# A change to a kernel

A Trainium2 kernel in raw Bass. Each change is traced through the code before it is run; then its result is given, and at the end why.

## The inputs

From the reference program:

~~~python
kernel_name = 'mk_gnn_preln_d4_gnn_r16_9cd523'
~~~

The reference program's inputs, by name, type and shape:

~~~text
x: float32 [625, 512]
src: int32 [20000]
dst: int32 [20000]
edge_weight: float32 [20000]
node_vec1: float32 [625, 1]
L0_gnn_W_conv: float32 [512, 128]
L0_gnn_b_conv: float32 [128]
L0_gnn_W_lin: float32 [128, 512]
L0_gnn_b_lin: float32 [512]
L1_gnn_W_l: float32 [512, 512]
L1_gnn_W_r: float32 [512, 512]
L1_gnn_b: float32 [512]
L2_gnn_f_w1: float32 [64, 16]
L2_gnn_f_b1: float32 [16]
L2_gnn_f_w2: float32 [16, 16]
L2_gnn_f_b2: float32 [16]
L2_gnn_s1_w: float32 [4, 16, 512]
L2_gnn_s1_b: float32 [4, 512]
L2_gnn_b1_w: float32 [4, 16, 512]
L2_gnn_b1_b: float32 [4, 512]
L2_gnn_wq: float32 [4, 512, 512]
L2_gnn_bq: float32 [4, 512]
L2_gnn_wk: float32 [4, 512, 512]
L2_gnn_bk: float32 [4, 512]
L2_gnn_wv: float32 [4, 512, 512]
L2_gnn_bv: float32 [4, 512]
L2_gnn_wo: float32 [4, 512, 512]
L2_gnn_bo: float32 [4, 512]
L2_gnn_s2_w: float32 [4, 16, 512]
L2_gnn_s2_b: float32 [4, 512]
L2_gnn_b2_w: float32 [4, 16, 512]
L2_gnn_b2_b: float32 [4, 512]
L2_gnn_m_w1: float32 [4, 512, 512]
L2_gnn_m_b1: float32 [4, 512]
L2_gnn_m_w2: float32 [4, 512, 512]
L2_gnn_m_b2: float32 [4, 512]
L3_gnn_W_f: float32 [512, 4, 64]
L3_gnn_att_src_f: float32 [4, 64]
L3_gnn_att_dst_f: float32 [4, 64]
L3_gnn_bias_f: float32 [256]
L3_gnn_W_b: float32 [512, 4, 64]
L3_gnn_att_src_b: float32 [4, 64]
L3_gnn_att_dst_b: float32 [4, 64]
L3_gnn_bias_b: float32 [256]
L3_gnn_W_fuse: float32 [512, 512]
L3_gnn_b_fuse: float32 [512]
L3_gnn_bn_gamma: float32 [512]
L3_gnn_bn_beta: float32 [512]
~~~

## The kernel

This version passes the check below. Parts that the changes do not touch are left out, as marked.

~~~python
from contextlib import ExitStack
import numpy as np
import concourse.bass as bass
from concourse import mybir
F32 = mybir.dt.float32
F32R = mybir.dt.float32r
BF16 = mybir.dt.bfloat16
F16 = mybir.dt.float16
I32 = mybir.dt.int32
ALU = mybir.AluOpType
ACT = mybir.ActivationFunctionType
AX = mybir.AxisListType
P = 128
N = 625
NT = (N + P - 1) // P
NP = NT * P
TAIL = N - (NT - 1) * P
HALF = NP // 2
D = 512
KT = D // P
# ... lines 21 to 27 left out
BLOCKS = 4
HEADS = 4
DH = D // HEADS
L3H = 4
L3C = D // (2 * L3H)
# ... lines 33 to 36 left out
NOEDGE = -1e30
RING = 6
STAGE = 2
LAG = 3
PRE_BIG = ["src", "w", "base", "dst", "vec", "z1", "cond"] + [f"l0_{t}" for t in range(NT)]
MID_BIG = ["agg"] + [f"l1_{t}" for t in range(NT)]
def norm_order(ln):
    return [f"c{ln}_0", f"c{ln}_1", f"t{ln}_0", f"c{ln}_2", f"t{ln}_1", f"c{ln}_3", f"t{ln}_2",
            f"c{ln}_4", f"t{ln}_3", f"t{ln}_4"]
def attention_order():
    steps = []
    for k in range(HEADS * NT + LAG):
        if k < HEADS * NT:
            steps.append(("S", k))
        kk = k - LAG
        if kk >= NT and kk % NT == 0:
            steps.append(("PV", kk // NT - 1))
        if kk >= 0:
            steps.append(("T", kk))
# ... lines 56 to 61 stand in the diff
L3_BIG = ([f"l3_{t}" for t in range(NT)] + [f"mt{t}" for t in range(NT)] + ["as"]
          + [f"am{j}" for j in range(NJ)] + ["vt"]
          + ["vb0"] + sum([[f"vb{j + 1}", f"va{j}"] if j < NJ - 1 else [f"va{j}"] for j in range(NJ)], [])
          + [f"x{k}" for k in range(KT)] + [f"f{o}" for o in range(KT)])
PRE_ROW = ["brow", "deg"] + [f"h{t}" for t in range(NT)] + [f"o{t}" for t in range(NT)]
MID_ROW = [f"z{t}" for t in range(NT)] + sum([[f"r{t}", f"a{t}"] for t in range(NT)], [])
BLOCK_ROW = [f"wo{t}" for t in range(NT)] + [f"m2_{t}" for t in range(NT)]
L3_ROW = [f"H{t}" for t in range(NT)] + [f"P{j}" for j in range(NJ)] + [f"y{t}" for t in range(NT)]
NBIG, NROW = 3, 2
BIG0 = {n: i for i, n in enumerate(PRE_BIG + MID_BIG)}
BIGB = len(BIG0)
BIGBLK = {n: BIGB + i for i, n in enumerate(BLOCK_BIG)}
BIG3 = {n: BIGB + BLOCKS * len(BLOCK_BIG) + i for i, n in enumerate(L3_BIG)}
ROW0 = {n: i for i, n in enumerate(PRE_ROW + MID_ROW)}
ROWB = len(ROW0)
ROWBLK = {n: ROWB + i for i, n in enumerate(BLOCK_ROW)}
ROW3 = {n: ROWB + BLOCKS * len(BLOCK_ROW) + i for i, n in enumerate(L3_ROW)}
assert len(BLOCK_BIG) % NBIG == 0 and len(BLOCK_ROW) % NROW == 0
Q_CONV, Q_LIN, Q_L, Q_R = 0, 1, 2, 2 + KT
RING_BLK = 2 + 2 * KT
PERBLK = 6 * KT
VECS = 3 * BLOCKS * KT + 4 * KT + 1
RING_L3 = RING_BLK + BLOCKS * PERBLK
S_COND = RING_BLK
S_BLK = S_COND + 4
S_PERBLK = PERBLK + 4
S_L3 = S_BLK + BLOCKS * S_PERBLK
assert PERBLK % RING == 0 and S_PERBLK % STAGE == 0
WQ, WK, WV, WO, W1, W2 = (KT * i for i in range(6))
LN_L1, LN_IN, LN_BLK = NT, 2 * NT, 3 * NT
LN_L3 = LN_BLK + NT + BLOCKS * 2 * NT
XN_L3 = LN_BLK + BLOCKS * 2 * NT
def wide(ap640):
    return ap640.rearrange("p (h n) -> p h n", h=2)
def build(nc, a, out):
    ctx = ExitStack()
    with ctx:
# ... lines 99 to 110 left out
        raw = sb("raw", [P, STAGE, D], F32)
        condw = sb("condw", [P, 4, D], F32R)
        condT = sb("condT", [P, NP], F32R)
        bias = sb("bias", [P, 3, D], F32)
# ... lines 115 to 151 left out
        bqk = cols[:, 0:3 * BLOCKS * KT].rearrange("p (i n) -> p i n", i=3)
# ... lines 153 to 156 left out
        yT = arena3[:, 0:2 * KT * NP].rearrange("p (s k n) -> p s k n", s=2, k=KT)
        pT = arena3[:, :].rearrange("p (s k n) -> p s k n", s=2, k=NT)
        qT = arena1[:, 0:2 * HEADS * NP].rearrange("p (s k n) -> p s k n", s=2, k=HEADS)
        kT = arena1[:, 2 * HEADS * NP:4 * HEADS * NP].rearrange("p (s k n) -> p s k n", s=2, k=HEADS)
# ... lines 161 to 172 left out
        rbuf = acc[:, 4 * NP:6 * NP].rearrange("p (b n) -> p b n", b=2)
# ... lines 174 to 190 left out
        def bwide(u):
            return big[u % NBIG][:, :, 0:HALF]
        def bflat(u):
            return big[u % NBIG][:, :, :].rearrange("p h n -> p (h n)")[:, 0:NP]
        def brow(u):
            return row[u % NROW][:, :]
        big_full = sem("big_full")
        big_read = sem("big_read")
        row_full = sem("row_full")
        row_read = sem("row_read")
        raw_ld = [sem(f"raw_ld{i}") for i in range(STAGE)]
        split_done = sem("split_done")
# ... lines 203 to 238 left out
        rstd_up = sem("rstd_up")
        xn_up = sem("xn_up")
        z_up = sem("z_up")
        y1_up = sem("y1_up")
        yhi_up = sem("yhi_up")
# ... lines 244 to 246 left out
        xb_up = sem("xb_up")
# ... lines 248 to 263 left out
        hhi_up = sem("hhi_up")
        hlo_up = sem("hlo_up")
        shi_up = sem("shi_up")
# ... lines 267 to 288 left out
        def ld_count(n):
            dmas = {S_COND + i: 5 for i in range(4)}
            for b in range(BLOCKS):
                dmas |= {S_BLK + b * S_PERBLK + PERBLK + i: 5 for i in range(4)}
            return sum(16 * dmas.get(i, 1) for i in range(n % STAGE, n + 1, STAGE))
        LD_PERBLK = ld_count(S_BLK + S_PERBLK) - ld_count(S_BLK)
        def ringpart(m):
            return ringw[:, m % RING, 0, :], ringw[:, m % RING, 1, :]
        def wait_apart(eng, semaphore, value):
            eng.wait_ge(semaphore, value)
            if not isinstance(value, int):
                eng.nop(nofuse=True)
        block = ctx.enter_context(nc.Block())
        def item_used(eng, n):
            j, st = divmod(n, NT)
            if st < NT - 1:
# ... lines 305 to 324 stand in the diff
                    g.wait_ge(e_up, j * (NT - 1) + st + 1)
                else:
                    g.wait_ge(big_read, BIG3[f"va{j}"] + 1)
                m = mask[:, st, :] if j < L3H else maskT[:, st, :]
                g.tensor_tensor(ebuf[n % 3], ebuf[n % 3], m, ALU.add).then_inc(em_up, 1)
            for o in range(KT):
                g.wait_ge(bn_up, 3 * o + 3)
# ... lines 332 to 348 stand in the diff
                act.wait_ge(em_up, n + 1)
                act.activation(ebuf[n % 3], ebuf[n % 3], ACT.Exp, bias=l3s[:, 4, st, j:j + 1]).then_inc(p_up, 1)
            for k in range(KT):
                act.wait_ge(big_full, BIG3[f"x{k}"] + 1)
                act.activation(combT[:, 0, k, :], bflat(BIG3[f"x{k}"]), ACT.Identity, bias=l3col[:, 0, k:k + 1]).then_inc(comb_hi_up, 1)
            for o in range(KT):
                act.wait_ge(sh_up, 3 * o + 3)
                act.activation(fT[:, o, :], fT[:, o, :], ACT.Relu, bias=bnc[:, 3, o:o + 1], scale=bnc[:, 2, o:o + 1]).then_inc(fn_up, 1)
        def pe_l3(pe, turn_norm):
# ... lines 358 to 360 left out
            for t in range(NT):
                u = BIG3[f"mt{t}"]
                free_big(pe, u)
                for st in range(NT):
                    ins = pe.transpose(bflat(u)[:, st * P:(st + 1) * P], mask[:, st, t * P:(t + 1) * P], ident[:, :])
                ins.then_inc(big_full, 1)
            pe.wait_ge(split_done, S_L3 + KT)
            for t in range(NT):
                u = ROW3[f"H{t}"]
# ... lines 370 to 376 left out
                ins.then_inc(row_full, 1)
# ... lines 378 to 400 left out
            for n in range(NJ * NT):
# ... lines 402 to 409 left out
                ins.then_inc(*((p_used, 1) if st < NT - 1 else (row_full, 1)))
# ... lines 411 to 414 left out
            for k in range(KT):
                u = BIG3[f"x{k}"]
                free_big(pe, u)
                pe.wait_ge(row_read, ROW3[f"P{NJ - 1}"] + 1)
# ... lines 419 to 421 left out
            for o in range(KT):
# ... lines 423 to 425 left out
                pe.wait_ge(split_done, S_L3 + KT + o + 1)
                wide_mm(pe, u, sum([parts(wcol(RING_L3 + KT + o, k), both(combT, k)) for k in range(KT)], [])).then_inc(big_full, 1)
            pe.wait_ge(fn_up, KT)
            for t in range(NT):
# ... lines 430 to 433 left out
                ins.then_inc(row_full, 1)
        def dve_l3(dve, tile_stats, relu_norm, step):
# ... lines 436 to 500 left out
            for n in range(NJ * NT):
# ... lines 502 to 510 left out
                ins = dve.scalar_tensor_tensor(wide(ebuf[n % 3]), bwide(u), l3s[:, 3, st, j:j + 1], wide(vbrow[j % 2]), ALU.add, ALU.max)
# ... lines 512 to 515 left out
            for k in range(KT):
                dve.wait_ge(comb_hi_up, k + 1)
                dve.scalar_tensor_tensor(combT[:, 1, k, :], bflat(BIG3[f"x{k}"]), l3col[:, 0, k:k + 1], f32(combT[:, 0, k, :]),
                                         ALU.add, ALU.subtract).then_inc(big_read, 1)
            for o in range(KT):
                u = BIG3[f"f{o}"]
                dve.wait_ge(big_full, u + 1)
                dve.tensor_scalar(wide(fT[:, o, :]), bwide(u), l3col[:, 1, o:o + 1], None, ALU.add).then_inc(big_read, 1)
# ... lines 524 to 534 left out
                dve.tensor_tensor(bnc[:, 3, o:o + 1], l3col[:, 3, o:o + 1], bnc[:, 3, o:o + 1], ALU.subtract).then_inc(sh_up, 1)
            for t in range(NT):
                u = ROW3[f"y{t}"]
                dve.wait_ge(row_full, u + 1)
                dve.tensor_tensor(x[:, t, :], x[:, t, :], brow(u), ALU.add).then_inc(row_read, 1)
        def finish(sp):
            for t in range(NT):
                sp.wait_ge(row_read, ROW3[f"y{t}"] + 1)
                rows = TAIL if t == NT - 1 else P
                sp.dma_start(out[t * P:t * P + rows, :], x[0:rows, t, :]).then_inc(stored, 16)
            sp.wait_ge(stored, 16 * NT)
        @block.sync
        def _(sp):
            sp.wait_ge(e_clear, 2)
            full = (NG - 1) * GROUP
            for i, lst in enumerate((a["src"], a["dst"], a["edge_weight"])):
                to = edge[:, i, :] if i == 2 else edge[:, i, :].bitcast(I32)
                sp.dma_start(to[0:NG - 1, :], lst[0:full].rearrange("(g e) -> g e", e=GROUP)).then_inc(e_ld, 16)
                sp.dma_start(to[NG - 1:NG, 0:ELAST], lst[full:E].rearrange("(o e) -> o e", o=1)).then_inc(e_ld, 16)
# ... lines 554 to 559 left out
            def stage(n, src, it=0):
                if n >= STAGE:
                    sp.wait_ge(split_done, n - STAGE + 1 + it * S_PERBLK)
                to = raw[:, n % STAGE, :]
                if len(src.shape) == 3:
                    to = to.rearrange("p (k c) -> p k c", k=src.shape[1])
                sp.dma_start(to, src).then_inc(raw_ld[n % STAGE], 16)
            def stage_cond(n, w, b, it=0):
                sp.wait_ge(split_done, n - STAGE + 1 + it * S_PERBLK)
                for i in range(4):
                    sp.dma_start(raw[32 * i:32 * i + C16, n % STAGE, :], w).then_inc(raw_ld[n % STAGE], 16)
                sp.dma_start(raw[C16:P:32, n % STAGE, :], b.unsqueeze(0).broadcast_to([4, D])).then_inc(raw_ld[n % STAGE], 16)
# ... lines 572 to 575 left out
            by_col = {WQ: a["L2_gnn_wq"], WK: a["L2_gnn_wk"], W1: a["L2_gnn_m_w1"]}
            by_row = {WV: a["L2_gnn_wv"], WO: a["L2_gnn_wo"], W2: a["L2_gnn_m_w2"]}
# ... lines 578 to 583 left out
            with sp.Fori(0, BLOCKS) as it:
                for i, (w, b) in enumerate(conds):
                    stage_cond(S_COND + i, w[it], b[it], it)
                for q in (WQ, WK, WV, WO, W1, W2):
                    for i in range(KT):
                        src = columns(by_col[q][it], i) if q in by_col else by_row[q][it][i * P:(i + 1) * P, :]
                        stage(S_BLK + q + i, src, it)
            for i, (w, b) in enumerate(conds):
                stage_cond(S_L3 - 4 + i, w[BLOCKS - 1], b[BLOCKS - 1])
            for i, w in enumerate((a["L3_gnn_W_f"], a["L3_gnn_W_b"])):
                for j in range(2):
                    stage(S_L3 + 2 * i + j, w[2 * j * P:2 * (j + 1) * P].rearrange("(k p) h c -> p k (h c)", p=P))
# ... lines 596 to 631 stand in the diff
                for k in range(HEADS * NT):
# ... lines 633 to 660 stand in the diff
            def step(ins):
                own[0] += 1
                ins.then_inc(gstep, 1)
                g.wait_ge(gstep, own[0])
            step(g.memset(ident[:, :], 0.0))
            g.affine_select(out=ident[:, :], in_=ident[:, :], compare_op=ALU.not_equal, fill=1.0, base=0,
                            pattern=[[-1, P]], channel_multiplier=1).then_inc(const0, 1)
            g.memset(ones[:, :], 1.0).then_inc(const0, 1)
            step(g.memset(half[:, :], -0.5))
            g.iota(iota16[:, :], [[1, NP]], base=0, channel_multiplier=0,
                   allow_small_or_imprecise_dtypes=True).then_inc(const0, 1)
            step(g.memset(fcol[:, :], 0.0))
# ... lines 673 to 678 left out
            step(g.memset(f_w2[:, :], 0.0))
            v0 = 0
            for b in ("bq", "bk", "m_b1"):
                g.dma_start(vec[v0:v0 + BLOCKS * KT, :], a["L2_gnn_" + b].rearrange("b (k p) -> (b k) p", p=P)).then_inc(vec_ld, 16)
# ... lines 683 to 699 left out
                g.affine_select(out=fcol[:, 2:3], in_=fcol[:, 2:3], compare_op=ALU.not_equal, fill=1.0,
                                base=-(32 * i + C16), pattern=[[0, 1]], channel_multiplier=1).then_inc(cb_one, 1)
            g.dma_start(bias[:, 0, :], a["L0_gnn_b_lin"].partition_broadcast(P)).then_inc(col_ld, 16)
            g.dma_start(bias[:, 1, :], a["L1_gnn_b"].partition_broadcast(P)).then_inc(col_ld, 16)
            def rstd_of(i, slot):
                wait_apart(g, aggr_up, i + 1)
# ... lines 706 to 722 stand in the diff
                    if lo == 32:
                        ins.then_inc(clo1_up, 1)
                        g.wait_ge(clo1_up, nth + 1 + it * 4)
                ins.then_inc(split_done, 1)
                g.wait_ge(split_done, n + 1 + it * S_PERBLK)
# ... lines 728 to 734 stand in the diff
                with g.Fori(0, NG // 2) as gi:
                    for b in range(2):
                        gr = gi * 2 + b
                        c = kp * NG + gr + 1
                        hot = hot_dst[:, b, :, 0:WIN]
                        g.wait_ge(hot_dst_up, c)
                        for i in range(3):
                            ins = g.tensor_tensor(
                                hot_dst[:, b, :, (i + 1) * WIN:(i + 2) * WIN], hot,
                                w_part[:, i, :, bass.ds(gr, 1)].broadcast_to([P, CH, WIN]), ALU.mult)
                        ins.then_inc(hot_w_up, 1)
            g.wait_ge(w_up, 3)
            g.tensor_tensor(degs[:, 2, :], degs[:, 1, :], half[:, :], ALU.pow).then_inc(dpow_up, 1)
            for t in range(NT):
                g.wait_ge(xn_up, t + 1)
                g.wait_ge(row_read, ROW0["brow"] + 1)
# ... lines 751 to 788 stand in the diff
                        act.activation(pT[:, 0, :, (k % NT) * P:(k % NT + 1) * P], bflat(u).rearrange("p (k n) -> p k n", k=NT),
                                       ACT.Copy).then_inc(phi_up, 1)
                    else:
# ... lines 792 to 803 stand in the diff
            act.activation(mask[0:C16, 2, :], mask[0:C16, 1, :], ACT.Sigmoid).then_inc(sig_done, 1)
            def turned_relu(u, i, t):
                act.wait_ge(big_full, u + 1)
                act.activation(yT[:, 0, :, t * P:(t + 1) * P], bflat(u)[:, 0:D].rearrange("p (k n) -> p k n", k=KT),
# ... lines 808 to 813 stand in the diff
            act.wait_ge(dinv_up, 1)
            for t in range(NT):
                act.wait_ge(row_full, ROW0[f"h{t}"] + 1)
# ... lines 817 to 824 stand in the diff
            act.activation(mask[:, :, :], mask[:, :, :], ACT.Ln).then_inc(ln_up, 1)
            for t in range(NT):
# ... lines 827 to 838 stand in the diff
                    ins = pe.matmul(big[u % NBIG][:, h, 0:HALF], l, r[:, h * HALF:(h + 1) * HALF],
                                    start=(i == 0), stop=(i == len(terms) - 1))
            return ins
        def row_mm(pe, to, terms):
            for i, (l, r) in enumerate(terms):
                ins = pe.matmul(to, l, r, start=(i == 0), stop=(i == len(terms) - 1))
# ... lines 845 to 847 left out
        def free_big(pe, u, it=0):
            if u >= NBIG:
                pe.wait_ge(big_read, u - NBIG + 1 + it)
        def free_row(pe, u, it=0):
            if u >= NROW:
                pe.wait_ge(row_read, u - NROW + 1 + it)
        def turn(pe, u, src, n):
            for k in range(n):
                ins = pe.transpose(bflat(u)[:, k * P:(k + 1) * P], src[:, k * P:(k + 1) * P], ident[:, :])
            return ins
        def wcol(m, k):
            return [w[:, k * P:(k + 1) * P] for w in ringpart(m)]
# ... lines 860 to 863 left out
        def pe_l2(pe):
            pe.wait_ge(condT_up, 2)
            with pe.Fori(0, BLOCKS) as it:
                nb, nr, ns = it * len(BLOCK_BIG), it * len(BLOCK_ROW), it * S_PERBLK
                def cond(ln, t):
                    u = BIGBLK[f"c{ln}_{t}"]
                    free_big(pe, u, nb)
                    if t == 0:
                        pe.wait_ge(split_done, S_COND + 2 * ln + 2 + ns)
# ... lines 873 to 875 left out
                def turn_y(ln, t):
                    u = BIGBLK[f"t{ln}_{t}"]
                    free_big(pe, u, nb)
                    pe.wait_ge(big_read, BIGBLK[f"c{ln}_{t}"] + nb + 1)
# ... lines 880 to 882 left out
                pe.wait_ge(big_read, BIGBLK["t0_4"] + nb + 1)
                for i in range(2):
                    for h in range(HEADS):
# ... lines 886 to 888 left out
                        pe.wait_ge(split_done, S_BLK + q + 1 + ns)
                        wide_mm(pe, u, sum([parts(wcol(RING_BLK + q, k), both(yT, k)) for k in range(KT)], [])).then_inc(big_full, 1)
                pe.wait_ge(split_done, S_BLK + WV + KT + ns)
                for t in range(NT):
                    u = BIGBLK[f"v{t}"]
                    free_big(pe, u, nb)
                    row_mm(pe, big[u % NBIG][:, 0, :], sum([parts(tile_of(yT, k, t), ringpart(RING_BLK + WV + k)) for k in range(KT)], [])).then_inc(big_full, 1)
                for what, k in ATT:
                    u = BIGBLK[f"{what}{k}"]
                    free_big(pe, u, nb)
                    if what == "S":
                        h, t = k // NT, k % NT
                        pe.wait_ge(big_read, BIGBLK[f"k{h}"] + nb + 1)
                        wide_mm(pe, u, parts(tile_of(qT, h, t), both(kT, h))).then_inc(big_full, 1)
                    elif what == "T":
                        pe.wait_ge(pn_up, it * HEADS * NT + k + 1)
                        turn(pe, u, pbuf[:, k % 4, :], NT).then_inc(big_full, 1)
                    else:
                        pe.wait_ge(big_read, BIGBLK[f"T{k * NT + NT - 1}"] + nb + 1)
                        pe.wait_ge(vlo_up, (it + 1) * NT)
                        wide_mm(pe, u, sum([parts([vrow[:, s, st, k * DH:(k + 1) * DH] for s in range(2)], both(pT, st))
                                            for st in range(NT)], [])).then_inc(big_full, 1)
                pe.wait_ge(big_read, BIGBLK["PV3"] + nb + 1)
                pe.wait_ge(split_done, S_BLK + WO + KT + ns)
                def out_row(t):
# ... lines 914 to 920 stand in the diff
                        rows += 1
                    (cond if n[0] == "c" else turn_y)(1, int(n[3]))
                pe.wait_ge(big_read, BIGBLK["t1_4"] + nb + 1)
                for o in range(KT):
                    u = BIGBLK[f"m{o}"]
                    free_big(pe, u, nb)
                    pe.wait_ge(split_done, S_BLK + W1 + o + 1 + ns)
                    wide_mm(pe, u, sum([parts(wcol(RING_BLK + W1 + o, k), both(yT, k)) for k in range(KT)], [])).then_inc(big_full, 1)
                pe.wait_ge(hlo_up, (it + 1) * KT)
                pe.wait_ge(split_done, S_BLK + W2 + KT + ns)
                for t in range(NT):
                    u = ROWBLK[f"m2_{t}"]
                    free_row(pe, u, nr)
                    row_mm(pe, brow(u)[:, :], sum([parts(tile_of(kT, k, t), ringpart(RING_BLK + W2 + k)) for k in range(KT)], [])).then_inc(row_full, 1)
        @block.tensor
        def _(pe):
# ... lines 937 to 954 left out
            pe.transpose(bflat(u)[:, 0:VECS], vec[:, :], ident[0:VECS, 0:VECS]).then_inc(big_full, 1)
# ... lines 956 to 966 left out
            def turn_norm(u, i, t):
                free_big(pe, u)
                pe.wait_ge(xn_up, i + 1)
# ... lines 970 to 975 left out
            with pe.Fori(0, passes + 1) as kp:
                with pe.Fori(0, NG // 2) as gi:
                    for b in range(2):
                        c = kp * NG + gi * 2 + b + 1
                        to = bflat(b)
# ... lines 981 to 994 left out
            pe.wait_ge(split_done, Q_LIN + 1)
            row_mm(pe, brow(ROW0["brow"])[:, :], parts([bc_hl[:, 0, :], bc_hl[:, 1, :]], ringpart(Q_LIN))).then_inc(row_full, 1)
            pe.wait_ge(diag_up, NT)
            to = brow(ROW0["deg"])
# ... lines 999 to 1003 left out
            ins.then_inc(row_full, 1)
            for t in range(NT):
                u = ROW0[f"h{t}"]
                free_row(pe, u)
                row_mm(pe, brow(u)[:, 0:P], sum([parts(tile_of(yT, k, t), wcol(Q_CONV, k)) for k in range(KT)], [])).then_inc(row_full, 1)
# ... lines 1009 to 1011 left out
            pe.wait_ge(row_read, ROW0["h4"] + 1)
            wide_mm(pe, u, sum([parts(both(h0, st), both(adj, st)) for st in range(NT)], [])).then_inc(big_full, 1)
# ... lines 1014 to 1021 left out
            for t in range(NT):
# ... lines 1023 to 1025 left out
                row_mm(pe, brow(u)[:, :], sum([parts(tile_of(yT, k, t), ringpart(Q_L + k)) for k in range(KT)], [])).then_inc(row_full, 1)
            pe.wait_ge(split_done, Q_R + KT)
            pe.wait_ge(clo_up, NT)
            for t in range(NT):
                u = ROW0[f"r{t}"]
                free_row(pe, u)
                row_mm(pe, brow(u)[:, :], sum([parts(tile_of(yT, k, t), ringpart(Q_R + k)) for k in range(KT)], [])).then_inc(row_full, 1)
                u = ROW0[f"a{t}"]
                pe.wait_ge(row_read, ROW0["z4"] + 1)
                free_row(pe, u)
                row_mm(pe, brow(u)[:, :], sum([parts(tile_of(adj, st, t), both(vrow, st)) for st in range(NT)], [])).then_inc(row_full, 1)
            pe_l2(pe)
            pe_l3(pe, turn_norm)
        def dve_l2(dve, tile_stats, normalise, f32):
            for t in range(NT):
# ... lines 1041 to 1043 left out
                dve.wait_ge(xn_up, LN_IN + t + 1)
# ... lines 1045 to 1047 left out
            with dve.Fori(0, BLOCKS) as it:
                nb, nr = it * len(BLOCK_BIG), it * len(BLOCK_ROW)
                def scaled(ln, t):
# ... lines 1051 to 1053 left out
                    dve.wait_ge(big_full, u + nb + 1)
                    dve.wait_ge(xn_up, i + 1)
                    if t >= 2:
                        dve.wait_ge(big_full, BIGBLK[f"t{ln}_{t - 2}"] + nb + 1)
                    dve.scalar_tensor_tensor(ybuf[:, t % 2, :], big[u % NBIG][:, 0, :], 1.0, xn[:, t % 2, :],
                                             ALU.add, ALU.mult).then_inc(y1_up, 1)
                    dve.wait_ge(y1_up, it * 2 * NT + ln * NT + t + 1)
                    dve.tensor_tensor(ybuf[:, t % 2, :], big[u % NBIG][:, 1, :], ybuf[:, t % 2, :], ALU.add).then_inc(big_read, 1)
                def turned_rest(ln, t):
                    u = BIGBLK[f"t{ln}_{t}"]
                    dve.wait_ge(yhi_up, 2 * NT + it * 2 * NT + ln * NT + t + 1)
                    dve.tensor_tensor(yT[:, 1, :, t * P:(t + 1) * P], bflat(u)[:, 0:D].rearrange("p (k n) -> p k n", k=KT),
                                      f32(yT[:, 0, :, t * P:(t + 1) * P]), ALU.subtract).then_inc(big_read, 1)
                def residual(name, t, xb, i, slot):
                    u = ROWBLK[f"{name}{t}"]
                    dve.wait_ge(row_full, u + nr + 1)
                    dve.wait_ge(xb_up, xb)
                    dve.tensor_tensor(z[:, t, :], brow(u)[:, :], z[:, t, :], ALU.add).then_inc(row_read, 1)
                    dve.wait_ge(row_read, u + nr + 1)
# ... lines 1073 to 1075 left out
                for i, to in enumerate((qT, kT)):
                    for h in range(HEADS):
                        u = BIGBLK["qk"[i] + str(h)]
                        dve.wait_ge(qkhi_up, it * 2 * HEADS + i * HEADS + h + 1)
                        dve.scalar_tensor_tensor(wide(to[:, 1, h, :]), bwide(u), bqk[:, i, bass.ds(it * KT + h, 1)],
                                                 wide(f32(to[:, 0, h, :])), ALU.add, ALU.subtract).then_inc(big_read, 1)
                for t in range(NT):
                    u = BIGBLK[f"v{t}"]
                    dve.wait_ge(bias_ld, 48 * it + 48)
                    dve.wait_ge(big_full, u + nb + 1)
                    if t >= 2:
                        dve.wait_ge(vlo_up, it * NT + t - 1)
                    dve.tensor_tensor(vbuf[:, t % 2, :], big[u % NBIG][:, 0, :], bias[:, 0, :], ALU.add).then_inc(big_read, 1)
                heads = it * HEADS * NT
                for what, k in ATT + [("last", 0)]:
                    if what == "S":
                        u = BIGBLK[f"S{k}"]
                        t = k % NT
                        if k >= 4:
                            dve.wait_ge(big_full, BIGBLK[f"T{k - 4}"] + nb + 1)
                        wait_apart(dve, big_full, u + nb + 1)
                        dve.tensor_tensor_reduce(wide(pbuf[:, k % 4, :]), bwide(u), wide(mask[:, t, :]), 1.0, -3e38,
                                                 ALU.add, ALU.max, smax[:, k:k + 1]).then_inc(big_read, 1)
                        dve.wait_ge(big_read, u + nb + 1)
                        dve.tensor_scalar(nsmax[:, k:k + 1], smax[:, k:k + 1], -DH ** -0.5, None, ALU.mult).then_inc(nb_up, 1)
                    if what == "S" and k >= 1 or (what, k) == ("T", HEADS * NT - LAG):
                        j = k - 1 if what == "S" else HEADS * NT - 1
                        dve.wait_ge(exp_up, heads + j + 1)
                        dve.reciprocal(rden[:, j:j + 1], den[:, j:j + 1]).then_inc(rden_up, 1)
                    if what == "T":
                        u, t = BIGBLK[f"T{k}"], k % NT
                        dve.wait_ge(phi_up, heads + k + 1)
                        dve.tensor_tensor(pT[:, 1, :, t * P:(t + 1) * P], bflat(u).rearrange("p (k n) -> p k n", k=NT),
                                          f32(pT[:, 0, :, t * P:(t + 1) * P]), ALU.subtract).then_inc(big_read, 1)
                    elif what == "PV":
                        u = BIGBLK[f"PV{k}"]
                        dve.wait_ge(ohi_up, it * HEADS + k + 1)
                        dve.tensor_tensor(wide(qT[:, 1, k, :]), bwide(u), wide(f32(qT[:, 0, k, :])), ALU.subtract).then_inc(big_read, 1)
                xb = NT + it * 2 * NT + 1
                done = 0
                for n in norm_order(1):
                    while done < NT and n[0] == "c" and done < int(n[3]) + 2:
# ... lines 1118 to 1130 stand in the diff
                dve.tensor_tensor(x[:, t, :], x[:, t, :], z[:, t, :], ALU.add).then_inc(x_up, 1)
        @block.vector
        def _(dve):
            own = [0]
            def step(ins):
                own[0] += 1
                ins.then_inc(dstep, 1)
                dve.wait_ge(dstep, own[0])
            def f32(ap):
                return ap.bitcast(F32)
# ... lines 1141 to 1146 left out
            step(dve.tensor_copy(edge[0:NG, 3, :], edge[0:NG, 0, :].bitcast(I32)))
            step(dve.tensor_copy(edge[0:NG, 4, :], edge[0:NG, 1, :].bitcast(I32)))
            step(dve.tensor_reduce(mnmx[0:NG, 0:1], edge[0:NG, 4, :], AX.X, ALU.min))
            step(dve.tensor_reduce(mnmx[0:NG, 1:2], edge[0:NG, 4, :], AX.X, ALU.max))
            step(dve.tensor_tensor(mnmx[0:NG, 2:3], mnmx[0:NG, 1:2], mnmx[0:NG, 0:1], ALU.subtract))
# ... lines 1152 to 1154 left out
            for name, to in (("src", src_col), ("w", w_col)):
                dve.wait_ge(big_full, BIG0[name] + 1)
                dve.tensor_copy(to[:, :, :], bflat(BIG0[name])[:, 0:CH * NG].rearrange("p (j g) -> p j g", j=CH)).then_inc(big_read, 1)
# ... lines 1158 to 1160 left out
            dve.tensor_reduce(span[:, 0:1], bflat(u)[:, NG:2 * NG], AX.X, ALU.max).then_inc(big_read, 1)
            u = BIG0["dst"]
            dve.wait_ge(big_full, u + 1)
            dve.tensor_tensor(dst_rel[:, :, :], bflat(u)[:, 0:CH * NG].rearrange("p (j g) -> p j g", j=CH),
                              base_f[:, :].unsqueeze(1).broadcast_to([P, CH, NG]), ALU.subtract).then_inc(big_read, 1)
# ... lines 1166 to 1178 left out
            dve.tensor_copy(cols[:, :], bflat(u)[:, 0:VECS]).then_inc(big_read, 1)
# ... lines 1180 to 1197 left out
            dve.tensor_scalar(wide(z1), big[u % NBIG][0:C16, :, 0:HALF], fcol[0:C16, 3:4], None, ALU.add).then_inc(big_read, 1)
# ... lines 1199 to 1204 left out
            dve.tensor_scalar(wide(ct), bwide(u), fcol[:, 2:3], None, ALU.add).then_inc(big_read, 1)
# ... lines 1206 to 1208 left out
            dve.tensor_tensor(condT[64:P, :], ct[64:P], f32(condT[64:P, :]), ALU.subtract).then_inc(condT_up, 1)
# ... lines 1210 to 1213 left out
            def normalise(i, ixn, slot, src, t):
                dve.wait_ge(rstd_up, i + 1)
                dve.tensor_scalar(xn[:, t % 2, :], src, mv[:, slot, 0:1], rstd[:, slot:slot + 1],
                                  ALU.subtract, ALU.mult).then_inc(xn_up, 1)
            def turned_rest(u, i, t):
                dve.wait_ge(yhi_up, i + 1)
                dve.scalar_tensor_tensor(yT[:, 1, :, t * P:(t + 1) * P], bflat(u)[:, 0:D].rearrange("p (k n) -> p k n", k=KT),
                                         0.0, f32(yT[:, 0, :, t * P:(t + 1) * P]), ALU.max, ALU.subtract).then_inc(big_read, 1)
# ... lines 1222 to 1364 left out
~~~

## The check

Each version is built for the chip and then run in the instruction-level simulator with its race detector on. The run must end, and the outputs must be finite and agree with the reference within bounds. A version can fail by a data race, a semaphore race, a deadlock, NaN or inf, wrong values, a read of memory that it has not written, or a refusal by the build. The simulator fills memory that was never written with NaN and refuses most reads of bytes that still belong to an earlier tile.

## Change 1, to the kernel above

~~~diff
--- before.py
+++ after.py
@@ -56,6 +56,10 @@
     steps.append(("PV", HEADS - 1))
     return steps
 ATT = attention_order()
+ATT_ACT = sum([[e for e in step if e[0] != "S"] + [e for e in step if e[0] == "S"] for step in [
+    ATT[i:j] for i, j in zip([i for i, e in enumerate(ATT) if e[0] == "S"],
+                             [i for i, e in enumerate(ATT) if e[0] == "S"][1:] + [len(ATT)])]], [])
+IN_HEADS = (4, 6, 8, 10)
 BLOCK_BIG = (norm_order(0) + [f"q{h}" for h in range(HEADS)] + [f"k{h}" for h in range(HEADS)]
              + [f"v{t}" for t in range(NT)] + [f"{a}{b}" for a, b in ATT] + norm_order(1)
              + [f"m{o}" for o in range(KT)])
@@ -305,20 +309,17 @@
                 eng.wait_ge(p_used, j * (NT - 1) + st + 1)
             else:
                 eng.wait_ge(row_full, ROW3[f"P{j}"] + 1)
-        def pool_l3(g, rstd_of, split):
+        def pool_l3(g, rstd_of, rest):
             def item(i):
-                split(S_L3 + i, ringpart(RING_L3 + i))
-            g.wait_ge(row_full, ROWB + BLOCKS * len(BLOCK_ROW))
+                rest(S_L3 + i, ringpart(RING_L3 + i))
             item(2)
             for t in range(NT):
                 rstd_of(LN_L3 + t, t)
             item(3)
+            g.wait_ge(row_full, ROWB + BLOCKS * len(BLOCK_ROW))
             g.memset(Hx[:, :, :, L3C:L3C + 1], 1.0).then_inc(one_up, 1)
-            item(KT)
-            item(KT + 1)
-            g.wait_ge(row_full, ROW3["H4"] + 1)
-            item(KT + 2)
-            item(KT + 3)
+            for i in range(KT):
+                item(KT + i)
             for n in range(NJ * NT):
                 j, st = divmod(n, NT)
                 if st < NT - 1:
@@ -332,17 +333,23 @@
                 g.tensor_scalar(bnc[:, 0, o:o + 1], mv3[:, o, 1:2], EPS, 1.0, ALU.add, ALU.mult).then_inc(bn_eps_up, 1)
                 g.wait_ge(bn_eps_up, o + 1)
                 g.tensor_tensor(bnc[:, 1, o:o + 1], bnc[:, 0, o:o + 1], half[:, 0:1], ALU.pow).then_inc(bn_rstd_up, 1)
-        def act_l3(act, turned_relu):
+        def act_l3(act, high, turned_relu):
+            def item(i):
+                high(S_L3 + i, ringpart(RING_L3 + i)[0])
             act.wait_ge(row_read, ROWB + BLOCKS * len(BLOCK_ROW))
             for i, n in enumerate(("L3_gnn_att_src_", "L3_gnn_att_dst_")):
                 for d in range(2):
                     act.dma_start(bias[:, i, d * L3H * L3C:(d + 1) * L3H * L3C],
                                   a[n + "fb"[d]].rearrange("h c -> (h c)").partition_broadcast(P)).then_inc(bias_ld, 16)
             for t in range(NT):
+                if t < 4:
+                    item(2 + t)
                 turned_relu(BIG3[f"l3_{t}"], 0, t)
             for t in range(NT):
                 act.wait_ge(row_full, ROW3[f"H{t}"] + 1)
                 act.activation(Hx[:, t, :, 0:L3C], brow(ROW3[f"H{t}"]).rearrange("p (j c) -> p j c", j=NJ), ACT.Copy).then_inc(hx_up, 1)
+            item(6)
+            item(7)
             act.wait_ge(as_up, 2)
             for n in range(NJ * NT):
                 j, st = divmod(n, NT)
@@ -596,36 +603,30 @@
             for i in range(KT):
                 stage(S_L3 + KT + i, columns(a["L3_gnn_W_fuse"], i))
             finish(sp)
-        def pool_l2(g, rstd_of, split, split_cond):
+        def pool_l2(g, rstd_of, rest, rest_cond):
             for i in range(4):
-                split_cond(S_COND + i, i, i)
-            for t in range(NT):
-                rstd_of(LN_IN + t, t)
+                rest_cond(S_COND + i, i, i, behind=LN_IN + i - 1 if i else None)
+                rstd_of(LN_IN + i, i)
+            rstd_of(LN_IN + NT - 1, NT - 1)
             for i in range(2):
-                g.wait_ge(row_full, ROW0["z4"] + 1)
-                split(S_BLK + i, ringpart(RING_BLK + i))
+                rest(S_BLK + i, ringpart(RING_BLK + i))
             for t in range(NT):
                 rstd_of(LN_BLK + t, NT + t)
             with g.Fori(0, BLOCKS) as it:
-                nb, nr = it * len(BLOCK_BIG), it * len(BLOCK_ROW)
-                def quarters(q, first, last, used, v):
-                    g.wait_ge(used, v)
+                def rests(q, first, last):
                     for i in range(first, last):
-                        split(S_BLK + q + i, ringpart(RING_BLK + q + i), it)
-                quarters(WQ, 2, KT, row_full, ROWB + nr)
-                quarters(WK, 0, 2, row_full, ROWB + nr)
+                        rest(S_BLK + q + i, ringpart(RING_BLK + q + i), it)
+                def add_bias(ln, t, b):
+                    g.wait_ge(xn_up, LN_BLK + it * 2 * NT + ln * NT + t + 1)
+                    g.tensor_tensor(z[:, t, :], z[:, t, :], bias[:, b, :], ALU.add).then_inc(xb_up, 1)
+                rests(WQ, 2, KT)
+                rests(WK, 0, 2)
                 g.wait_ge(bias_ld, 48 * it + 48)
                 for t in range(NT):
-                    g.wait_ge(xn_up, LN_BLK + it * 2 * NT + t + 1)
-                    g.tensor_tensor(z[:, t, :], z[:, t, :], bias[:, 1, :], ALU.add).then_inc(xb_up, 1)
-                quarters(WK, 2, 3, big_full, BIGBLK["q0"] + nb + 1)
-                quarters(WK, 3, 4, big_full, BIGBLK["q1"] + nb + 1)
-                quarters(WV, 0, 1, big_full, BIGBLK["q2"] + nb + 1)
-                quarters(WV, 1, 2, big_full, BIGBLK["q3"] + nb + 1)
-                quarters(WV, 2, 3, big_full, BIGBLK["k0"] + nb + 1)
-                quarters(WV, 3, 4, big_full, BIGBLK["k1"] + nb + 1)
-                quarters(WO, 0, 1, big_full, BIGBLK["k2"] + nb + 1)
-                quarters(WO, 1, 2, big_full, BIGBLK["k3"] + nb + 1)
+                    add_bias(0, t, 1)
+                rests(WK, 2, KT)
+                rests(WV, 0, KT)
+                rests(WO, 0, 2)
                 for t in range(NT):
                     g.wait_ge(vhi_up, it * NT + t + 1)
                     g.tensor_tensor(vrow[:, 1, t, :], vbuf[:, t % 2, :], vrow[:, 0, t, :].bitcast(F32), ALU.subtract).then_inc(vlo_up, 1)
@@ -633,28 +634,25 @@
                     wait_apart(g, rden_up, it * HEADS * NT + k + 1)
                     g.tensor_scalar(pbuf[:, k % 4, :], pbuf[:, k % 4, :], rden[:, k:k + 1], flag[:, 1, k % NT:k % NT + 1],
                                     ALU.mult, ALU.mult).then_inc(pn_up, 1)
-                    if k in (4, 6, 8, 10):
-                        i = (k - 4) // 2
-                        quarters(WO if i < 2 else W1, (i + 2) % KT, (i + 2) % KT + 1, big_full, BIGBLK["v4"] + nb + 1)
+                    if k in IN_HEADS:
+                        i = IN_HEADS.index(k)
+                        rests(WO if i < 2 else W1, (i + 2) % KT, (i + 2) % KT + 1)
                 for t in range(NT):
                     rstd_of(LN_BLK + it * 2 * NT + NT + t, t)
-                quarters(W1, 2, 4, row_full, ROWBLK["wo4"] + nr + 1)
+                rests(W1, 2, KT)
                 for t in range(NT):
-                    g.wait_ge(xn_up, LN_BLK + it * 2 * NT + NT + t + 1)
-                    g.tensor_tensor(z[:, t, :], z[:, t, :], bias[:, 2, :], ALU.add).then_inc(xb_up, 1)
-                quarters(W2, 0, 2, row_full, ROWBLK["wo4"] + nr + 1)
-                for o in range(KT):
-                    g.wait_ge(hhi_up, it * KT + o + 1)
-                    g.tensor_tensor(kT[:, 1, o, :], rbuf[:, o % 2, :], kT[:, 0, o, :].bitcast(F32), ALU.subtract).then_inc(hlo_up, 1)
-                    if o < 2:
-                        quarters(W2, 2 + o, 3 + o, big_full, BIGBLK[f"m{o}"] + nb + 1)
+                    add_bias(1, t, 2)
+                    if t in (1, 2):
+                        rests(W2, t - 1, t)
+                rests(W2, 2, KT)
                 for i in range(4):
-                    split_cond(S_BLK + PERBLK + i, i, 4 + i, it)
-                    rstd_of(LN_BLK + (it + 1) * 2 * NT + i, NT + i)
+                    tile = LN_BLK + (it + 1) * 2 * NT + i
+                    rest_cond(S_BLK + PERBLK + i, i, 4 + i, it, behind=tile - 2 if i >= 2 else None)
+                    if i >= 1:
+                        rstd_of(tile - 1, NT + i - 1)
                 for i in range(2):
-                    g.wait_ge(big_full, BIGBLK["m3"] + nb + 1)
-                    split(S_BLK + S_PERBLK + i, ringpart(RING_BLK + i), it)
-                rstd_of(LN_BLK + (it + 1) * 2 * NT + NT - 1, 2 * NT - 1)
+                    rest(S_BLK + S_PERBLK + i, ringpart(RING_BLK + i), it)
+                    rstd_of(LN_BLK + (it + 1) * 2 * NT + 3 + i, NT + 3 + i)
         @block.gpsimd
         def _(g):
             own = [0]
@@ -706,17 +704,16 @@
                 g.tensor_scalar(veps[:, slot:slot + 1], mv[:, slot, 1:2], EPS, 1.0, ALU.add, ALU.mult).then_inc(eps_up, 1)
                 g.wait_ge(eps_up, i + 1)
                 g.tensor_tensor(rstd[:, slot:slot + 1], veps[:, slot:slot + 1], half[:, 0:1], ALU.pow).then_inc(rstd_up, 1)
-            def split(n, to, it=0):
-                r = raw[:, n % STAGE, :]
-                wait_apart(g, raw_ld[n % STAGE], ld_count(n) + it * LD_PERBLK)
-                g.tensor_copy(to[0], r).then_inc(shi_up, 1)
+            def rest(n, to, it=0):
                 g.wait_ge(shi_up, n + 1 + it * S_PERBLK)
-                g.tensor_tensor(to[1], r, to[0].bitcast(F32), ALU.subtract).then_inc(split_done, 1)
-            def split_cond(n, kind, nth, it=0):
+                g.tensor_tensor(to[1], raw[:, n % STAGE, :], to[0].bitcast(F32), ALU.subtract).then_inc(split_done, 1)
+            def rest_cond(n, kind, nth, it=0, behind=None):
+                if behind is None:
+                    g.wait_ge(split_done, n + it * S_PERBLK)
+                else:
+                    g.wait_ge(rstd_up, behind + 1)
                 r = raw[:, n % STAGE, :]
                 to = condw[:, kind, :]
-                wait_apart(g, raw_ld[n % STAGE], ld_count(n) + it * LD_PERBLK)
-                g.tensor_copy(to, r).then_inc(shi_up, 1)
                 g.wait_ge(shi_up, n + 1 + it * S_PERBLK)
                 for lo in (32, 96):
                     ins = g.tensor_tensor(to[lo:lo + 32, :], r[lo:lo + 32, :], to[lo:lo + 32, :].bitcast(F32), ALU.subtract)
@@ -728,7 +725,7 @@
             for t in range(NT):
                 rstd_of(t, t)
             for m in range(RING):
-                split(m, ringpart(m))
+                rest(m, ringpart(m))
             g.wait_ge(w_ready, 2)
             passes = g.value_load(span_i[0:1, 1:2], min_val=0, max_val=NP // WIN)
             with g.Fori(0, passes + 1) as kp:
@@ -751,38 +748,47 @@
                 g.tensor_tensor(x[:, t, :], x[:, t, :], bias[:, 0, :], ALU.add).then_inc(xb_up, 1)
             for t in range(NT):
                 rstd_of(LN_L1 + t, NT + t)
-            for m, used, v in ((6, row_full, ROW0["h4"]), (7, row_full, ROW0["o4"]), (8, row_full, ROW0["z4"]), (9, row_full, ROW0["z4"])):
-                g.wait_ge(used, v + 1)
-                split(m, ringpart(m))
-            pool_l2(g, rstd_of, split, split_cond)
-            pool_l3(g, rstd_of, split)
-        def act_l2(act):
+            for m in range(RING, RING_BLK):
+                rest(m, ringpart(m))
+            pool_l2(g, rstd_of, rest, rest_cond)
+            pool_l3(g, rstd_of, rest)
+        def act_l2(act, high):
             with act.Fori(0, BLOCKS) as it:
                 nb, nr = it * len(BLOCK_BIG), it * len(BLOCK_ROW)
+                def highs(q, first, last):
+                    for i in range(first, last):
+                        high(S_BLK + q + i, ringpart(RING_BLK + q + i)[0], it)
+                def turned(ln, t):
+                    u = BIGBLK[f"t{ln}_{t}"]
+                    act.wait_ge(big_full, u + nb + 1)
+                    act.activation(yT[:, 0, :, t * P:(t + 1) * P], bflat(u)[:, 0:D].rearrange("p (k n) -> p k n", k=KT),
+                                   ACT.Copy).then_inc(yhi_up, 1)
                 act.wait_ge(row_read, ROWB + nr)
                 for i, b in enumerate(("bv", "bo", "m_b2")):
                     act.dma_start(bias[:, i, :], a["L2_gnn_" + b][it].partition_broadcast(P)).then_inc(bias_ld, 16)
-                def turned(ln):
-                    for t in range(NT):
-                        u = BIGBLK[f"t{ln}_{t}"]
-                        act.wait_ge(big_full, u + nb + 1)
-                        act.activation(yT[:, 0, :, t * P:(t + 1) * P], bflat(u)[:, 0:D].rearrange("p (k n) -> p k n", k=KT),
-                                       ACT.Copy).then_inc(yhi_up, 1)
-                turned(0)
+                for t in range(NT):
+                    if t < 4:
+                        highs((WQ, WK)[t // 2], (t + 2) % KT, (t + 2) % KT + 1)
+                    turned(0, t)
                 for i, to in enumerate((qT, kT)):
                     for h in range(HEADS):
                         u = BIGBLK["qk"[i] + str(h)]
                         act.wait_ge(big_full, u + nb + 1)
                         act.activation(wide(to[:, 0, h, :]), bwide(u), ACT.Identity,
                                        bias=bqk[:, i, bass.ds(it * KT + h, 1)]).then_inc(qkhi_up, 1)
+                        n = i * HEADS + h + 2
+                        highs((WK, WV, WO)[n // KT], n % KT, n % KT + 1)
                 for t in range(NT):
                     act.wait_ge(big_read, BIGBLK[f"v{t}"] + nb + 1)
                     act.activation(vrow[:, 0, t, :], vbuf[:, t % 2, :], ACT.Copy).then_inc(vhi_up, 1)
-                for what, k in ATT:
+                for what, k in ATT_ACT:
                     if what == "S":
                         act.wait_ge(nb_up, it * HEADS * NT + k + 1)
                         act.activation(pbuf[:, k % 4, :], pbuf[:, k % 4, :], ACT.Exp, bias=nsmax[:, k:k + 1],
                                        scale=DH ** -0.5, accum_out=den[:, k:k + 1]).then_inc(exp_up, 1)
+                        if k in IN_HEADS:
+                            i = IN_HEADS.index(k)
+                            highs(WO if i < 2 else W1, (i + 2) % KT, (i + 2) % KT + 1)
                     elif what == "T":
                         u = BIGBLK[f"T{k}"]
                         act.wait_ge(big_full, u + nb + 1)
@@ -792,12 +798,28 @@
                         u = BIGBLK[f"PV{k}"]
                         act.wait_ge(big_full, u + nb + 1)
                         act.activation(wide(qT[:, 0, k, :]), bwide(u), ACT.Copy).then_inc(ohi_up, 1)
-                turned(1)
+                for t in range(NT):
+                    turned(1, t)
+                    if t == 2:
+                        act.wait_ge(row_full, ROWBLK["wo4"] + nr + 1)
+                    if t >= 2:
+                        highs((W1, W1, W2)[t - 2], (2, 3, 0)[t - 2], (3, 4, 1)[t - 2])
+                highs(W2, 1, 2)
                 for o in range(KT):
                     act.wait_ge(big_read, BIGBLK[f"m{o}"] + nb + 1)
                     act.activation(kT[:, 0, o, :], rbuf[:, o % 2, :], ACT.Copy).then_inc(hhi_up, 1)
+                    if o < 2:
+                        highs(W2, 2 + o, 3 + o)
+                    else:
+                        for i in (2 * o - 4, 2 * o - 3):
+                            high(S_BLK + PERBLK + i, condw[:, i, :], it)
+                for i in range(2):
+                    high(S_BLK + S_PERBLK + i, ringpart(RING_BLK + i)[0], it)
         @block.scalar
         def _(act):
+            def high(n, to, it=0):
+                act.wait_ge(raw_ld[n % STAGE], ld_count(n) + it * LD_PERBLK)
+                act.activation(to, raw[:, n % STAGE, :], ACT.Copy).then_inc(shi_up, 1)
             act.wait_ge(emb_up, 1)
             act.activation(tmp64[4], tmp64[3], ACT.Sin).then_inc(sin_done, 1)
             act.wait_ge(big_read, BIG0["z1"] + 1)
@@ -808,6 +830,8 @@
                                ACT.Relu).then_inc(yhi_up, 1)
             for t in range(NT):
                 turned_relu(BIG0[f"l0_{t}"], t, t)
+            for m in range(RING):
+                high(m, ringpart(m)[0])
             act.wait_ge(diag_up, NT)
             for t in range(NT):
                 act.activation(adj[:, 0, t, :], w_acc[:, t, :], ACT.Copy).then_inc(whi_up, 1)
@@ -817,8 +841,11 @@
                 act.activation(h0[:, 0, t, :], brow(ROW0[f"h{t}"])[:, 0:P], ACT.Copy, scale=degs[:, 3, t:t + 1]).then_inc(h0hi_up, 1)
             act.wait_ge(big_full, BIG0["agg"] + 1)
             act.activation(wide(aT[:, 0, :]), bwide(BIG0["agg"]), ACT.Copy).then_inc(ahi_up, 1)
+            high(RING, ringpart(RING)[0])
             for t in range(NT):
                 act.activation(adj[:, 0, t, :], cnt_acc[:, t, :], ACT.Copy).then_inc(chi_up, 1)
+            act.wait_ge(row_full, ROW0["o4"] + 1)
+            high(RING + 1, ringpart(RING + 1)[0])
             for t in range(NT):
                 turned_relu(BIG0[f"l1_{t}"], NT + t, t)
             act.wait_ge(clamp_up, 1)
@@ -827,12 +854,19 @@
                 act.wait_ge(row_full, ROW0[f"z{t}"] + 1)
                 act.activation(vrow[:, 0, t, :], brow(ROW0[f"z{t}"]), ACT.Copy).then_inc(zhi_up, 1)
             for t in range(NT):
+                if t == 0:
+                    for m in range(RING + 2, RING_BLK):
+                        high(m, ringpart(m)[0])
+                else:
+                    high(S_COND + t - 1, condw[:, t - 1, :])
                 act.wait_ge(row_read, ROW0[f"a{t}"] + 1)
                 if t >= 2:
                     act.wait_ge(l1p_up, t - 1)
                 act.activation(sg[:, t % 2, :], t2[:, t % 2, :], ACT.Sigmoid).then_inc(gate_up, 1)
-            act_l2(act)
-            act_l3(act, turned_relu)
+            for i in range(2):
+                high(S_BLK + i, ringpart(RING_BLK + i)[0])
+            act_l2(act, high)
+            act_l3(act, high, turned_relu)
         def wide_mm(pe, u, terms):
             for i, (l, r) in enumerate(terms):
                 for h in range(2):
@@ -914,7 +948,8 @@
                     u = ROWBLK[f"wo{t}"]
                     free_row(pe, u, nr)
                     row_mm(pe, brow(u)[:, :], sum([parts(tile_of(qT, h, t), ringpart(RING_BLK + WO + h)) for h in range(HEADS)], [])).then_inc(row_full, 1)
-                rows = 0
+                out_row(0)
+                rows = 1
                 for n in norm_order(1):
                     if rows < NT and n[0] == "c":
                         out_row(rows)
@@ -1118,13 +1153,17 @@
                         residual("wo", done, xb + done, LN_BLK + it * 2 * NT + NT + done, done)
                         done += 1
                     (scaled if n[0] == "c" else turned_rest)(1, int(n[3]))
-                for o in range(KT):
-                    u = BIGBLK[f"m{o}"]
-                    dve.wait_ge(big_full, u + nb + 1)
-                    if o >= 2:
-                        dve.wait_ge(hlo_up, it * KT + o - 1)
-                    dve.tensor_scalar(wide(rbuf[:, o % 2, :]), bwide(u), bqk[:, 2, bass.ds(it * KT + o, 1)], 0.0,
-                                      ALU.add, ALU.max).then_inc(big_read, 1)
+                for o in range(KT + 1):
+                    if o < KT:
+                        u = BIGBLK[f"m{o}"]
+                        dve.wait_ge(big_full, u + nb + 1)
+                        if o >= 2:
+                            dve.wait_ge(hlo_up, it * KT + o - 1)
+                        dve.tensor_scalar(wide(rbuf[:, o % 2, :]), bwide(u), bqk[:, 2, bass.ds(it * KT + o, 1)], 0.0,
+                                          ALU.add, ALU.max).then_inc(big_read, 1)
+                    if o >= 1:
+                        dve.wait_ge(hhi_up, it * KT + o)
+                        dve.tensor_tensor(kT[:, 1, o - 1, :], rbuf[:, (o - 1) % 2, :], f32(kT[:, 0, o - 1, :]), ALU.subtract).then_inc(hlo_up, 1)
                 for t in range(NT):
                     residual("m2_", t, xb + NT + t, LN_BLK + (it + 1) * 2 * NT + t, NT + t)
             for t in range(NT):
~~~

### Trace

1. Hunks in order.
- Adds `ATT_ACT`, a regrouping of `ATT`, and `IN_HEADS`.
- `pool_l3`: `rest` for `split`; the `ROWB + BLOCKS*len(BLOCK_ROW)` wait moves after item(3); the `H4` wait goes.
- `act_l3`: ACT writes the high half of the L3 ring parts.
- `pool_l2`: `quarters` with its reuse waits goes; `rests`, `add_bias`, `rest_cond(behind=...)` appear; the `hlo_up` subtraction leaves Pool.
- `split` becomes `rest`: only `to[1]`, behind `shi_up`.
- Pool prelude: the reuse waits for m=6..9 go.
- `act_l2`: loops over `ATT_ACT`, inserts `highs`; `turned(1, t)` has a `wo4` wait at t=2.
- `@block.scalar`: `high` waits `raw_ld`, copies, increments `shi_up`; calls for n=0..15.
- PE: `out_row(0)` is issued before the loop, so wo1 to wo4 each come one cond step earlier.
- DVE: the `kT` low subtraction joins the m loop, one step late.

2. Does each `high` still wait for the PE reader of its ring slot, since m reuses slot m%6? Prelude: m=6 replaces Q_CONV and follows ACT's wait on `agg`, which PE issues after the h matmuls and after `row_read` h4. m=7 replaces Q_LIN behind `act.wait_ge(row_full, ROW0["o4"] + 1)`. m=8, 9, 10, 11 replace Q_L 0..3 (slots 2..5), and ACT has waited for `row_full` of z4. All four old waits have a counterpart.

3. Block reuse. WQ2, WQ3, WK0, WK1 replace Q_R 0..3 at it=0, or W2 0..3 later; `act.wait_ge(row_read, ROWB + nr)` means every previous row was produced and read. After q0 comes n=2, WK2, over WQ0, which q0 has read; q1 gives WK3 over WQ1; q2 gives WV0 over WQ2; k0 gives n=6, WV2 over WK0; k3 gives n=9, WO1 over WK3. WO2, WO3, W1 0, W1 1 replace WV0..3 after ACT's `big_read` v4. W1 2, 3 and W2 0, 1 follow the `wo4` wait; W2 2, 3 follow m0, m1. Next WQ0, WQ1 replace W1 2, 3 after m3. Each slot's reader is done. The low half is written behind `shi_up`, so it inherits the order.

4. Do the raw slots cycle? `high(n)` needs the load, which needs `split_done` n-1, that is, `rest(n-2)`. ACT order is 0..5, 6, 7, 8, 9, then 10..13 at t=1..4, then 14, 15. For `high(13)` Pool must finish item 11, which follows `rstd_of(LN_IN)`; `gate_up` for tile 0 was issued before that. No cycle shows, although the DVE lines between are left out. `rest_cond(10)` waits `split_done` 10, `rest(9)`'s increment, which Pool has issued.

5. Is the `wo4` wait after `turned(1, 2)` reachable? PE now issues wo0, then wo1, c0, wo2, c1, t0, wo3, c2, t1, wo4, c3, t2. By t2, wo4 has been issued; DVE performs residuals 0 and 1 before c0 and one before each of c1, c2, c3, which frees the two row banks. Reachable.

6. `ATT_ACT` now. `attention_order` runs k = 0..22. For k<20 it appends S k; with kk = k-3 it appends PV when kk≥5 and kk%5==0, then T kk. The tail of `ATT` is S18, PV2, T15, S19, T16, T17, T18, T19, PV3.
The slices are cut at each S: `ATT[i:j]`, with the last j equal to `len(ATT)`. Each slice is emitted as its non-S entries, then its S.

7. First trips: S0, S1, S2 stand alone. Slice [S3, T0] becomes T0, S3. T0 needs `pn_up` 1, which needs `rden_up` 1. DVE's S1 trip computes it after `exp_up` 1, given by ACT at S0. Fine.
Middle: [S8, PV0, T5] becomes PV0, T5, S8. PV0 needs T4 read and `vlo_up`; T5 needs exp of S5. All earlier on ACT, so fine. At k=4, `highs(WO,2,3)` follows S4, and Pool reaches its `rests` after pn of k=4; fine.

8. Last slice. It is [S19, T16, T17, T18, T19, PV3], since there is no later S to cut it. It becomes T16, T17, T18, T19, PV3, S19. So ACT meets T19 and PV3 before the exponential of S19. Can T19 be full without it?
- ACT at T19: `act.wait_ge(big_full, u + nb + 1)` with u = BIGBLK["T19"].
- PE for T19: `pe.wait_ge(pn_up, it * HEADS * NT + k + 1)`, 20 at it=0.
- Pool's twentieth `pn_up`: `wait_apart(g, rden_up, it * HEADS * NT + k + 1)`, 20.
- DVE's twentieth `rden_up`: at ("T", 17), j = 19, `dve.wait_ge(exp_up, heads + j + 1)`, 20.
- `exp_up` is incremented only in ACT's "S" branch; S0..S18 give 19. The twentieth is S19, behind T19 in ACT's program.

9. Could another increment fill the count? `big_full` is raised by PE in program order, and T19's increment follows its own `pn_up` wait, so nothing after it can help. `exp_up`, `rden_up` and `pn_up` each gain one per k in the printed loops. ScalarE's queue is strict FIFO as the Trainium skill's PSUM page states, so S19 cannot overtake the blocked T19. DVE in fact stops at its T17 trip, so `big_read` for T17 also never comes. The cycle is closed at it=0 on every schedule.

10. Remaining places. DVE m loop: rbuf slot o%2 is rewritten at o≥2 behind `hlo_up` o-1, which also follows ACT's read through `hhi_up`; at o=2 it needs `hlo_up` 1, issued at trip 1. Final trip o=4 handles kT 3. Closed. condw is rewritten after t1_4, hence after all cond matmuls. L3: items 2..5 are placed before `turned_relu` 0..3, in stage order. Part of PE's L3 is left out, so reuse there is not settled, but execution does not get that far.

11. Weighing: ring, raw and rbuf reuse hold on the printed lines. The final `ATT_ACT` slice puts S19's exponential after T19 and PV3, which need it. The wait cycle ACT, PE, Pool, DVE, ACT is met in the first block. The forecast is a deadlock.

Verdict before the run: it deadlocks (chance of passing: 3 in 100).

### Result

The version deadlocked.

~~~text
DeadlockException: Deadlock detected!
simulate(): machine quiescent with 20 timeline(s) still parked — deadlock:
  core 0 I-1571: parked on SemWait { wait: SyncWait { sync_type: semaphore, id: 100, ant_name: Some("big_full"), wait_mode: sem_ge_reg, wait_value: None, wait_reg: Some("Activation_tmp_1568") }, receive_overhead_ns: 8 }
  core 0 I-239: parked on SemWait { wait: SyncWait { sync_type: semaphore, id: 106, ant_name: Some("split_done"), wait_mode: sem_ge_reg, wait_value: None, wait_reg: Some("SP_tmp_236") }, receive_overhead_ns: 0 }
  core 0 I-3368: parked on SemWait { wait: SyncWait { sync_type: semaphore, id: 165, ant_name: Some("pn_up"), wait_mode: sem_ge_reg, wait_value: None, wait_reg: Some("PE_tmp_3365") }, receive_overhead_ns: 29 }
  core 0 I-5577: parked on SemWait { wait: SyncWait { sync_type: semaphore, id: 163, ant_name: Some("exp_up"), wait_mode: sem_ge_reg, wait_value: None, wait_reg: Some("DVE_tmp_5574") }, receive_overhead_ns: 7 }
[cut]
~~~

## Trying a fix

Step 8 found it: Activation is parked on `big_full`, PE on `pn_up` and DVE on `exp_up`, its T19 cycle. SP's `split_done` wait follows from it; the cut list shows no Pool entry. S19 must precede T17, so `ATT_ACT` must end its last regrouped step after T16.

~~~diff
--- before.py
+++ after.py
@@ -59,5 +59,5 @@
 ATT_ACT = sum([[e for e in step if e[0] != "S"] + [e for e in step if e[0] == "S"] for step in [
     ATT[i:j] for i, j in zip([i for i, e in enumerate(ATT) if e[0] == "S"],
-                             [i for i, e in enumerate(ATT) if e[0] == "S"][1:] + [len(ATT)])]], [])
+                             [i for i, e in enumerate(ATT) if e[0] == "S"][1:] + [ATT.index(("T", HEADS * NT - LAG))])]], []) + ATT[ATT.index(("T", HEADS * NT - LAG)):]
 IN_HEADS = (4, 6, 8, 10)
 BLOCK_BIG = (norm_order(0) + [f"q{h}" for h in range(HEADS)] + [f"k{h}" for h in range(HEADS)]
~~~

ScalarE now runs T16, S19, T17, T18, T19, PV3. T16 needs only the exponential of S16, and S19 supplies the twentieth `exp_up` before DVE's T17 trip needs it. Every entry still occurs once, so the counts hold. The new risk is a fault that the stop hid: the `wo4` wait, the feed-forward and raw-slot handover, or the L3 items, where DVE lines are left out. The printed orders there close, so a pass is likely. Chance of passing: 85 in 100.

The patched version passed the check.

The passing run confirms the new order in the simulator; it was not run on a chip. The patch cures the cycle and keeps T16 ahead of S19; T17 and T18 could have stayed ahead of it too. "S19 must precede T17" is false: of ACT's entries only T19, and PV3 behind it, need `exp_up` at 20, so the last regrouped step could also end after T17 or T18. "T16 needs only the exponential of S16" is false: its `free_big` wait needs PV2 read, after DVE's wait for S17's exponential. No other hunk was tested alone.

## Why change 1 failed

The deciding rule is in the code's own waits: an engine's list may move an entry back only as far as nothing ahead of it waits, through other engines, for that entry. Before the change ACT looped over `ATT` itself, where each "S" entry comes first in its step, so the last exponential preceded all that needs it. The Trainium skill's PSUM page adds that ScalarE's queue is strict FIFO, so a chip would hang as well (not run).

The trace in hindsight. The forecast was right. Step 6 gave the tail of `ATT` and the cut at `len(ATT)`, and step 8 decided the case by listing the final slice. Recounted, T19 may take its PSUM buffer once T16 is read, so PE does reach its `pn_up` wait. Step 4 (the DVE lines between) and step 10 (part of PE's L3) rested partly on left-out lines. The patched version keeps the ring, `rbuf` and `condw` code that steps 2 to 5 and 10 examined, and it passed, which supports them in the simulator. The trace named no second fault, and the run showed none.

To carry over. When an engine's step list is regrouped by cutting at a marker, write out the last group: entries after the final marker can be pulled ahead of work they wait for through other engines.
